# A change to a kernel

A Trainium2 kernel in raw Bass. Each change is traced through the code before it is run; then its result is given, and at the end why.

## The inputs

From the reference program:

~~~python
kernel_name = 'mk_adaln_ffn_d1_seqx_r8_192d27'
_drawn_inputs = setup_inputs
def setup_inputs(seed: int=0):
    np.random.seed(seed)
    _w = jnp.asarray
    def _rec_inputs():
        import jax
        import jax.numpy as jnp
        _rk = jax.random.key(seed)
        x = -7.109e-05 + 0.9999 * jax.random.normal(jax.random.fold_in(_rk, 1), (32, 32, 256), jnp.float32)
        _lenS = 32 - jax.random.randint(jax.random.fold_in(_rk, 7), (32,), 0, max(1, 32 // 4) + 1, jnp.int32)
        _lenS2 = 32 - jax.random.randint(jax.random.fold_in(_rk, 8), (32,), 0, max(1, 32 // 4) + 1, jnp.int32)
        itok_B_1_198 = jax.random.randint(jax.random.fold_in(_rk, 11), (32,), 1, 199, jnp.int32)
        return (x, itok_B_1_198)
    x, itok_B_1_198 = _rec_inputs()
    def _L0_cond_setup():
        import jax, jax.numpy as jnp
        import numpy as np
        B, C, T = (128, 32, 256)
        S, D = (200, 32)
        key = jax.random.key(seed)
        k1, k2, k3 = jax.random.split(key, 3)
        x = jax.random.normal(k1, (B, C, T), dtype=jnp.float32)
        conditions = jax.random.randint(k2, (B,), 0, S, dtype=jnp.int64)
        weights = jax.random.normal(k3, (S, C, D), dtype=jnp.float32) / jnp.sqrt(jnp.float32(C))
        return {'x': x, 'conditions': conditions, 'weights': weights}
    _L0_cond_all = _L0_cond_setup()
    _L0_cond_in = {k: v for k, v in _L0_cond_all.items() if k in ('weights',)}
    del _L0_cond_all
    def _L0_ffn_setup():
        import jax, jax.numpy as jnp
        import numpy as np
        H = 256
        E = 64
        I = 64
        SI = 64
        TOP_K = 8
        B, T = (2, 64)
        key = jax.random.key(seed)
        ks = jax.random.split(key, 8)
        s = 0.02
        return {'h': jax.random.normal(ks[0], (B, T, H), jnp.float32), 'gate_w': jax.random.normal(ks[1], (E, H), jnp.float32) * s, 'gu_w': jax.random.normal(ks[2], (E, 2 * I, H), jnp.float32) * s, 'dp_w': jax.random.normal(ks[3], (E, H, I), jnp.float32) * s, 'sh_gate_w': jax.random.normal(ks[4], (SI, H), jnp.float32) * s, 'sh_up_w': jax.random.normal(ks[5], (SI, H), jnp.float32) * s, 'sh_down_w': jax.random.normal(ks[6], (H, SI), jnp.float32) * s, 'sh_gate1_w': jax.random.normal(ks[7], (1, H), jnp.float32) * s}
    _L0_ffn_all = _L0_ffn_setup()
    _L0_ffn_in = {k: v for k, v in _L0_ffn_all.items() if k in ('gate_w', 'gu_w', 'dp_w', 'sh_gate_w', 'sh_up_w', 'sh_down_w', 'sh_gate1_w')}
    del _L0_ffn_all
    return {'x': x, 'itok_B_1_198': itok_B_1_198, 'L0_cond_weights': _L0_cond_in['weights'], 'L0_ffn_gate_w': _L0_ffn_in['gate_w'], 'L0_ffn_gu_w': _L0_ffn_in['gu_w'], 'L0_ffn_dp_w': _L0_ffn_in['dp_w'], 'L0_ffn_sh_gate_w': _L0_ffn_in['sh_gate_w'], 'L0_ffn_sh_up_w': _L0_ffn_in['sh_up_w'], 'L0_ffn_sh_down_w': _L0_ffn_in['sh_down_w'], 'L0_ffn_sh_gate1_w': _L0_ffn_in['sh_gate1_w']}
def setup_inputs(seed=0):
    import zlib
    import numpy as np
    out = dict(_drawn_inputs(seed))
    spreads = {}
    factors = {'L0_cond_weights': 8.0,
     'L0_ffn_gate_w': 8.0,
     'L0_ffn_gu_w': 8.0,
     'L0_ffn_dp_w': 8.0,
     'L0_ffn_sh_gate_w': 8.0,
     'L0_ffn_sh_up_w': 8.0,
     'L0_ffn_sh_down_w': 8.0,
     'L0_ffn_sh_gate1_w': 8.0}
    for name, (base, spread) in spreads.items():
        noise = np.random.default_rng([zlib.crc32(name.encode()), seed]).standard_normal(out[name].shape)
        drawn = base * np.exp(spread * noise) if base else spread * noise
        out[name] = jnp.asarray(drawn.astype(out[name].dtype))
    for name, factor in factors.items():
        out[name] = (out[name] * factor).astype(out[name].dtype)
    return out
~~~

## The kernel

This version passes the check below.

~~~python
from contextlib import ExitStack
import concourse.bass as bass
from concourse import mybir
BATCH, CHAN, TIME = 32, 32, 256
STATES, COND = 200, 32
TOKENS = BATCH * COND
HALF = TOKENS // 2
KC = TIME // 128
EXPERTS, INNER, TOP = 64, 64, 8
PAIRS = EXPERTS // 2
LOGITS = EXPERTS + 2
BLOCKS = TOKENS // 128
GROUPS = BATCH * CHAN // 128
SLOTS = 4
WARM_UP = 20
LAG = 3
def adaln_moe_kernel(nc, x, x_t, itok, cond_w, router_w, gu_w, dp_w, sh_gu_w, sh_dp_w, out_t):
    f32, f32r, i32 = mybir.dt.float32, mybir.dt.float32r, mybir.dt.int32
    ALU = mybir.AluOpType
    ACT = mybir.ActivationFunctionType
    AX = mybir.AxisListType
    routing_dram = nc.dram_tensor("routing_dram", (EXPERTS + 1, TOKENS), f32, kind="Internal").ap()
    PIECES = [(0, 0, slice(0, HALF)), (0, 1, slice(0, HALF)), (1, 0, slice(HALF, TOKENS)),
              (1, 1, slice(HALF, HALF + HALF // 2)), (1, 1, slice(HALF + HALF // 2, TOKENS))]
    ctx = ExitStack()
    with ctx:
        def sb(name, shape, dt=f32):
            return ctx.enter_context(nc.sbuf_tensor(name, shape, dt))
        def ps(name, shape, dt=f32):
            return ctx.enter_context(nc.psum_tensor(name, shape, dt))
        def sem(name):
            return ctx.enter_context(nc.semaphore(name))
        x_sb = sb("x_sb", [128, GROUPS, TIME])
        itok_sb = sb("itok_sb", [BATCH, 1], i32)
        table_row = sb("table_row", [BATCH, 1], i32)
        gathered = sb("gathered", [BATCH, CHAN * COND])
        turned = sb("turned", [CHAN, COND, BATCH])
        diag = sb("diag", [128, GROUPS, 128])
        h_hi = sb("h_hi", [128, KC, TOKENS], f32r)
        h_lo = sb("h_lo", [128, KC, TOKENS], f32r)
        rw_raw = sb("rw_raw", [128, KC, LOGITS])
        rw_hi = sb("rw_hi", [128, KC, LOGITS], f32r)
        rw_lo = sb("rw_lo", [128, KC, LOGITS], f32r)
        top8 = sb("top8", [128, BLOCKS, TOP])
        shifted = sb("shifted", [128, BLOCKS, 2, EXPERTS])
        small = sb("small", [128, 2, 4 * TOP + 4])
        denom = sb("denom", [128, 2, 8])
        recip = sb("recip", [128, 2, 8])
        route = sb("route", [128, BLOCKS, EXPERTS + 1])
        logit_t = sb("logit_t", [LOGITS, TOKENS])
        route_t = sb("route_t", [EXPERTS + 1, TOKENS])
        ident = sb("ident", [128, 128])
        gu_raw = sb("gu_raw", [128, 2, KC * 256])
        gu_hi = sb("gu_hi", [128, 2, KC * 256], f32r)
        gu_lo = sb("gu_lo", [128, 2, KC * 256], f32r)
        dp_raw = sb("dp_raw", [128, 2, TIME])
        dp_hi = sb("dp_hi", [128, 2, TIME], f32r)
        dp_lo = sb("dp_lo", [128, 2, TIME], f32r)
        route_bc = sb("route_bc", [128, 2, TOKENS])
        silu_sb = sb("silu_sb", [128, 2, HALF])
        inter = sb("inter", [128, SLOTS, HALF])
        inter_hi = sb("inter_hi", [128, SLOTS, HALF], f32r)
        inter_lo = sb("inter_lo", [128, SLOTS, HALF], f32r)
        sh_gu_raw = sb("sh_gu_raw", [128, KC * 128])
        sh_gu_hi = sb("sh_gu_hi", [128, KC * 128], f32r)
        sh_gu_lo = sb("sh_gu_lo", [128, KC * 128], f32r)
        sh_dp_raw = sb("sh_dp_raw", [128, TIME])
        sh_dp_hi = sb("sh_dp_hi", [128, TIME], f32r)
        sh_dp_lo = sb("sh_dp_lo", [128, TIME], f32r)
        sh_route_bc = sb("sh_route_bc", [INNER, TOKENS])
        sh_silu = sb("sh_silu", [INNER, 2, HALF])
        sh_inter = sb("sh_inter", [INNER, 2, HALF])
        sh_inter_parts = sb("sh_inter_parts", [128, 2, HALF], f32r)
        xt_sb = sb("xt_sb", [128, KC, TOKENS])
        out_sb = sb("out_sb", [128, KC, TOKENS])
        acc = ps("acc", [128, KC * 2, HALF])
        gate_ps = ps("gate_ps", [128, 2, HALF])
        up_ps = ps("up_ps", [128, 2, HALF])
        itok_in = sem("itok_in")
        x_in = sem("x_in")
        rw_in = sem("rw_in")
        xt_in = sem("xt_in")
        gu_in = [sem(f"gu_in{s}") for s in range(2)]
        dp_in = [sem(f"dp_in{s}") for s in range(2)]
        route_in = [sem(f"route_in{s}") for s in range(2)]
        route_first_in = [[sem(f"route_first_in{s}{h}") for h in range(2)] for s in range(2)]
        table_row_ready = sem("table_row_ready")
        gather_in = sem("gather_in")
        turned_ready = sem("turned_ready")
        diag_zero = sem("diag_zero")
        diag_ready = sem("diag_ready")
        ident_step = sem("ident_step")
        h_ps_ready = sem("h_ps_ready")
        h_hi_ready = sem("h_hi_ready")
        h_ready = sem("h_ready")
        rw_hi_ready = sem("rw_hi_ready")
        rw_ready = sem("rw_ready")
        logit_t_ps_ready = sem("logit_t_ps_ready")
        logit_t_ready = sem("logit_t_ready")
        logits_ready = sem("logits_ready")
        router_step = sem("router_step")
        shifted_ready = sem("shifted_ready")
        exp_ready = sem("exp_ready")
        route_ready = sem("route_ready")
        route_t_ps_ready = sem("route_t_ps_ready")
        route_t_ready = sem("route_t_ready")
        route_out = sem("route_out")
        gu_hi_ready = sem("gu_hi_ready")
        gu_ready = sem("gu_ready")
        dp_hi_ready = sem("dp_hi_ready")
        dp_ready = sem("dp_ready")
        gate_done = sem("gate_done")
        up_done = sem("up_done")
        silu_done = sem("silu_done")
        gated = sem("gated")
        weighted = sem("weighted")
        inter_hi_ready = sem("inter_hi_ready")
        inter_ready = sem("inter_ready")
        down_done = sem("down_done")
        sh_gu_in = sem("sh_gu_in")
        sh_dp_in = sem("sh_dp_in")
        sh_route_in = sem("sh_route_in")
        sh_gu_hi_ready = sem("sh_gu_hi_ready")
        sh_gu_ready = sem("sh_gu_ready")
        sh_dp_hi_ready = sem("sh_dp_hi_ready")
        sh_dp_ready = sem("sh_dp_ready")
        sh_gate_up_done = sem("sh_gate_up_done")
        sh_silu_done = sem("sh_silu_done")
        sh_gated = sem("sh_gated")
        sh_weighted = sem("sh_weighted")
        sh_inter_hi_ready = sem("sh_inter_hi_ready")
        sh_inter_ready = sem("sh_inter_ready")
        acc_done = sem("acc_done")
        out_ready = sem("out_ready")
        stored = sem("stored")
        block = ctx.enter_context(nc.Block())
        @block.sync
        def _(sp):
            sp.dma_start(itok_sb[:, :], itok).then_inc(itok_in, 16)
            sp.dma_start(x_sb[:, :, :], x.rearrange("(g p) t -> p g t", p=128)).then_inc(x_in, 16)
            sp.dma_start(rw_raw[:, :, :], router_w.rearrange("(k p) e -> p k e", p=128)).then_inc(rw_in, 16)
            def load_gu(p, s):
                sp.dma_start(gu_raw[:, s, :], gu_w[bass.ds(p, 1), :, :].rearrange("a p n -> (a p) n")
                             ).then_inc(gu_in[s], 16)
            def load_dp(p, s):
                sp.dma_start(dp_raw[:, s, :], dp_w[bass.ds(p, 1), :, :].rearrange("a p n -> (a p) n")
                             ).then_inc(dp_in[s], 16)
            sp.wait_ge(gather_in, 16)
            load_gu(0, 0)
            load_gu(1, 1)
            sp.dma_start(sh_gu_raw[:, :], sh_gu_w).then_inc(sh_gu_in, 16)
            load_dp(0, 0)
            load_dp(1, 1)
            sp.dma_start(sh_dp_raw[:, :], sh_dp_w).then_inc(sh_dp_in, 16)
            sp.wait_ge(gu_ready, 1)
            load_gu(2, 0)
            sp.wait_ge(gu_ready, 2)
            load_gu(3, 1)
            sp.wait_ge(dp_ready, 1)
            load_dp(2, 0)
            def store_route(half):
                n = slice(half * HALF, (half + 1) * HALF)
                sp.wait_ge(route_t_ready, half + 1)
                sp.dma_start(routing_dram[:, n], route_t[:, n]).then_inc(route_out, 16)
            def load_route(p, s, n, arrived):
                rows = routing_dram[bass.ds(p * 2, 2), n].rearrange("e (o n) -> e o n", o=1)
                sp.dma_start(route_bc[:, s, n], rows.to_broadcast([2, INNER, n.stop - n.start])
                             ).then_inc(arrived, 16)
            halves = [slice(0, HALF), slice(HALF, TOKENS)]
            store_route(0)
            sp.wait_ge(route_out, 16)
            load_route(0, 0, halves[0], route_first_in[0][0])
            store_route(1)
            load_route(1, 1, halves[0], route_first_in[1][0])
            sp.wait_ge(route_out, 32)
            load_route(0, 0, halves[1], route_first_in[0][1])
            load_route(1, 1, halves[1], route_first_in[1][1])
            sp.dma_start(sh_route_bc[:, :], routing_dram[EXPERTS:EXPERTS + 1, :].to_broadcast([INNER, TOKENS])
                         ).then_inc(sh_route_in, 16)
            def refill_route(i, s):
                sp.wait_ge(weighted, i * 4 + (2 * s + 2))
                load_route(i * 2 + (s + 2), s, slice(0, TOKENS), route_in[s])
            def refill_gu(i, s):
                sp.wait_ge(gu_ready, i * 2 + (s + 3))
                load_gu(i * 2 + (s + 4), s)
            def refill_dp(i, s):
                sp.wait_ge(dp_ready, i * 2 + (s + 2))
                load_dp(i * 2 + (s + 3), 1 - s)
            refill_route(0, 0)
            refill_gu(0, 0)
            refill_dp(0, 0)
            sp.dma_start(xt_sb[:, :, :], x_t.rearrange("(k p) n -> p k n", p=128)).then_inc(xt_in, 16)
            refill_route(0, 1)
            refill_gu(0, 1)
            refill_dp(0, 1)
            last = PAIRS // 2 - 2
            with sp.Fori(1, last) as i:
                for s in range(2):
                    refill_route(i, s)
                    refill_gu(i, s)
                    refill_dp(i, s)
            refill_route(last, 0)
            refill_dp(last, 0)
            refill_route(last, 1)
            for n, (half, k, cols) in enumerate(PIECES):
                sp.wait_ge(out_ready, n + 1)
                sp.dma_start(out_t[k * 128:k * 128 + 128, cols], out_sb[:, k, cols]).then_inc(stored, 16)
            sp.wait_ge(stored, 16 * len(PIECES))
        @block.gpsimd
        def _(pool):
            pool.memset(ident[:, :], 0.0).then_inc(ident_step, 1)
            pool.wait_ge(ident_step, 1)
            pool.affine_select(out=ident[:, :], in_=ident[:, :], compare_op=ALU.not_equal, fill=1.0,
                               base=0, pattern=[[-1, 128]], channel_multiplier=1).then_inc(ident_step, 1)
            pool.wait_ge(table_row_ready, 1)
            pool.indirect_dma_start(
                out=gathered[:, :], out_offset=None, in_=cond_w,
                in_offset=bass.IndirectOffsetOnAxis(ap=table_row[:, 0:1], axis=0),
                bounds_check=STATES - 1, oob_is_err=False).then_inc(gather_in, 16)
            def weight(i, j, first):
                s, half = j // 2, j % 2
                pool.wait_ge(gated, i * 4 + (j + 1))
                if first:
                    pool.wait_ge(route_first_in[s][half], 16)
                elif half == 0:
                    pool.wait_ge(route_in[s], i * 16)
                pool.tensor_tensor(inter[:, j, :], inter[:, j, :],
                                   route_bc[:, s, half * HALF:(half + 1) * HALF], ALU.mult
                                   ).then_inc(weighted, 1)
            for j in range(SLOTS):
                weight(0, j, True)
            pool.wait_ge(sh_route_in, 16)
            for half in range(2):
                pool.wait_ge(sh_gated, half + 1)
                pool.tensor_tensor(sh_inter[:, half, :], sh_inter[:, half, :],
                                   sh_route_bc[:, half * HALF:(half + 1) * HALF], ALU.mult
                                   ).then_inc(sh_weighted, 1)
            with pool.Fori(1, PAIRS // 2) as i:
                for j in range(SLOTS):
                    weight(i, j, False)
        @block.scalar
        def _(act):
            act.wait_ge(rw_in, 16)
            act.activation(rw_hi[:, :, :], rw_raw[:, :, :], ACT.Copy).then_inc(rw_hi_ready, 1)
            def split_gu(i, s, first):
                act.wait_ge(gu_in[s], i * 16 + 16)
                if not first:
                    act.wait_ge(up_done, i * 4 + (2 * s - 2))
                act.activation(gu_hi[:, s, :], gu_raw[:, s, :], ACT.Copy).then_inc(gu_hi_ready, 1)
            def split_dp(i, s, first):
                act.wait_ge(dp_in[s], i * 16 + 16)
                if not first:
                    act.wait_ge(down_done, i * 4 + (2 * s - 2))
                act.activation(dp_hi[:, s, :], dp_raw[:, s, :], ACT.Copy).then_inc(dp_hi_ready, 1)
            def silu(i, j, first):
                act.wait_ge(gate_done, i * 4 + (j + 1))
                if not (first and j < 2):
                    act.wait_ge(gated, i * 4 + (j - 1))
                act.activation(silu_sb[:, j % 2, :], gate_ps[:, j % 2, :], ACT.Silu).then_inc(silu_done, 1)
            def inter_split(i, j, first):
                act.wait_ge(weighted, i * 4 + (j + 1))
                if not first:
                    act.wait_ge(down_done, i * 4 + (j - 3))
                act.activation(inter_hi[:, j % SLOTS, :], inter[:, j % SLOTS, :], ACT.Copy
                               ).then_inc(inter_hi_ready, 1)
            def h_split(half):
                for k in range(KC):
                    act.wait_ge(h_ps_ready, 2 * half + k + 1)
                    act.activation(h_hi[:, k, half * HALF:(half + 1) * HALF], acc[:, 2 * k + half, :], ACT.Copy
                                   ).then_inc(h_hi_ready, 1)
            def logit_t_copy(half):
                act.wait_ge(logit_t_ps_ready, half + 1)
                act.activation(logit_t[:, half * HALF:(half + 1) * HALF], acc[0:LOGITS, half, :], ACT.Copy
                               ).then_inc(logit_t_ready, 1)
            def route_t_copy(half):
                act.wait_ge(route_t_ps_ready, half + 1)
                act.activation(route_t[:, half * HALF:(half + 1) * HALF], acc[0:EXPERTS + 1, half, :], ACT.Copy
                               ).then_inc(route_t_ready, 1)
            def router_exp(half):
                act.wait_ge(shifted_ready, half + 1)
                act.activation(small[:, half, :], small[:, half, :], ACT.Exp).then_inc(exp_ready, 1)
                act.activation(shifted[:, 4 * half:4 * half + 4, :, :], shifted[:, 4 * half:4 * half + 4, :, :],
                               ACT.Exp).then_inc(exp_ready, 1)
            def shared_split_gu():
                act.wait_ge(sh_gu_in, 16)
                act.activation(sh_gu_hi[:, :], sh_gu_raw[:, :], ACT.Copy).then_inc(sh_gu_hi_ready, 1)
            def shared_split_dp():
                act.wait_ge(sh_dp_in, 16)
                act.activation(sh_dp_hi[:, :], sh_dp_raw[:, :], ACT.Copy).then_inc(sh_dp_hi_ready, 1)
            def shared_silu(half):
                act.wait_ge(sh_gate_up_done, half + 1)
                act.activation(sh_silu[:, half, :], gate_ps[0:INNER, half, :], ACT.Silu).then_inc(sh_silu_done, 1)
            def shared_inter_split(half):
                act.wait_ge(sh_weighted, half + 1)
                act.activation(sh_inter_parts[0:INNER, half, :], sh_inter[:, half, :], ACT.Copy
                               ).then_inc(sh_inter_hi_ready, 1)
            h_split(0)
            split_gu(0, 0, True)
            h_split(1)
            split_gu(0, 1, True)
            logit_t_copy(0)
            shared_split_gu()
            logit_t_copy(1)
            split_dp(0, 0, True)
            split_dp(0, 1, True)
            router_exp(0)
            silu(0, 0, True)
            silu(0, 1, True)
            route_t_copy(0)
            split_gu(1, 0, False)
            silu(0, 2, True)
            router_exp(1)
            silu(0, 3, True)
            route_t_copy(1)
            shared_silu(0)
            shared_silu(1)
            shared_split_dp()
            def slot(i, j, first=False, end=False):
                silu(i, j, False)
                if j == 0:
                    split_gu(i, 1, False)
                if j == 2 and not end:
                    split_gu(i + 1, 0, False)
                if j >= LAG:
                    inter_split(i, j - LAG, False)
                else:
                    inter_split(i - 1, j - LAG + SLOTS, first)
                if j % 2 == 1:
                    split_dp(i, j // 2, False)
            inter_split(0, 0, True)
            for j in range(SLOTS):
                slot(1, j, first=True)
            for half in range(2):
                shared_inter_split(half)
            with act.Fori(2, PAIRS // 2 - 1) as i:
                for j in range(SLOTS):
                    slot(i, j)
            for j in range(SLOTS):
                slot(PAIRS // 2 - 1, j, end=True)
            for j in range(SLOTS - LAG, SLOTS):
                inter_split(PAIRS // 2 - 1, j, False)
        @block.vector
        def _(dve):
            dve.memset(diag[:, :, :], 0.0).then_inc(diag_zero, 1)
            dve.wait_ge(itok_in, 16)
            dve.tensor_scalar(table_row[:, :], itok_sb[:, :], 0.0, float(STATES - 1), ALU.max, ALU.min
                              ).then_inc(table_row_ready, 1)
            dve.wait_ge(gather_in, 16)
            dve.transpose(turned[:, :, :], gathered[:, :].rearrange("b (c d) -> b d c", d=COND)
                          ).then_inc(turned_ready, 1)
            dve.wait_ge(diag_zero, 1)
            dve.wait_ge(turned_ready, 1)
            by_place = turned[:, :, :].rearrange("c d (g j) -> c j g d", j=4)
            for half in range(2):
                g = slice(4 * half, 4 * half + 4)
                for j in range(4):
                    dve.tensor_copy(diag[32 * j:32 * j + 32, g, 32 * j:32 * j + 32], by_place[:, j, g, :]
                                    ).then_inc(diag_ready, 1)
            dve.wait_ge(rw_hi_ready, 1)
            dve.tensor_tensor(rw_lo[:, :, :], rw_raw[:, :, :], rw_hi[:, :, :].bitcast(f32), ALU.subtract
                              ).then_inc(rw_ready, 1)
            def h_split(half):
                hs = slice(half * HALF, (half + 1) * HALF)
                for k in range(KC):
                    dve.wait_ge(h_hi_ready, 2 * half + k + 1)
                    dve.tensor_tensor(h_lo[:, k, hs], acc[:, 2 * k + half, :], h_hi[:, k, hs].bitcast(f32),
                                      ALU.subtract).then_inc(h_ready, 1)
            def split_gu(i, s):
                dve.wait_ge(gu_hi_ready, i * 2 + (s + 1))
                dve.tensor_tensor(gu_lo[:, s, :], gu_raw[:, s, :], gu_hi[:, s, :].bitcast(f32), ALU.subtract
                                  ).then_inc(gu_ready, 1)
            def split_dp(i, s):
                dve.wait_ge(dp_hi_ready, i * 2 + (s + 1))
                dve.tensor_tensor(dp_lo[:, s, :], dp_raw[:, s, :], dp_hi[:, s, :].bitcast(f32), ALU.subtract
                                  ).then_inc(dp_ready, 1)
            def gate(i, j, first):
                dve.wait_ge(silu_done, i * 4 + (j + 1))
                dve.wait_ge(up_done, i * 4 + (j + 1))
                if not first:
                    dve.wait_ge(inter_ready, i * 4 + (j - 3))
                dve.tensor_tensor(inter[:, j, :], silu_sb[:, j % 2, :], up_ps[:, j % 2, :], ALU.mult
                                  ).then_inc(gated, 1)
            def inter_split(i, j):
                dve.wait_ge(inter_hi_ready, i * 4 + (j + 1))
                dve.tensor_tensor(inter_lo[:, j, :], inter[:, j, :], inter_hi[:, j, :].bitcast(f32), ALU.subtract
                                  ).then_inc(inter_ready, 1)
            steps = [0]
            def step(ins):
                steps[0] += 1
                ins.then_inc(router_step, 1)
            def router_shift(half):
                b4 = slice(4 * half, 4 * half + 4)
                logits = acc[:, 2 + half, 0:4 * LOGITS].rearrange("p (b e) -> p b e", b=4)
                dve.wait_ge(logits_ready, half + 1)
                for b in range(4):
                    step(dve.max(top8[:, 4 * half + b, :], logits[:, b, 0:EXPERTS]))
                step(dve.tensor_scalar(small[:, half, 4 * TOP:4 * TOP + 4], logits[:, :, EXPERTS], -1.0, None,
                                       ALU.mult))
                dve.wait_ge(router_step, steps[0] - 1)
                for b in range(4):
                    step(dve.match_replace(shifted[:, 4 * half + b, 1, :], top8[:, 4 * half + b, :],
                                           logits[:, b, 0:EXPERTS], -3.0e38))
                step(dve.tensor_tensor(small[:, half, 0:4 * TOP].rearrange("p (b e) -> p b e", b=4),
                                       top8[:, b4, :], top8[:, b4, 0:1].to_broadcast([128, 4, TOP]), ALU.subtract))
                step(dve.tensor_tensor(shifted[:, b4, 0, :], logits[:, :, 0:EXPERTS],
                                       top8[:, b4, 0:1].to_broadcast([128, 4, EXPERTS]), ALU.subtract))
                dve.wait_ge(router_step, steps[0])
                dve.tensor_tensor(shifted[:, b4, 1, :], shifted[:, b4, 1, :],
                                  top8[:, b4, 0:1].to_broadcast([128, 4, EXPERTS]), ALU.subtract
                                  ).then_inc(shifted_ready, 1)
            def router_normalise(half):
                b4 = slice(4 * half, 4 * half + 4)
                dve.wait_ge(exp_ready, 2 * half + 1)
                step(dve.tensor_reduce(denom[:, half, 0:4],
                                       small[:, half, 0:4 * TOP].rearrange("p (b e) -> p b e", b=4), AX.X, ALU.add))
                step(dve.tensor_scalar(denom[:, half, 4:8], small[:, half, 4 * TOP:4 * TOP + 4], 1.0, None, ALU.add))
                dve.wait_ge(router_step, steps[0])
                step(dve.reciprocal(recip[:, half, :], denom[:, half, :]))
                dve.wait_ge(exp_ready, 2 * half + 2)
                step(dve.tensor_tensor(route[:, b4, 0:EXPERTS], shifted[:, b4, 0, :], shifted[:, b4, 1, :],
                                       ALU.subtract))
                dve.wait_ge(router_step, steps[0])
                dve.tensor_copy(route[:, b4, EXPERTS], recip[:, half, 4:8]).then_inc(route_ready, 1)
                dve.tensor_tensor(route[:, b4, 0:EXPERTS], route[:, b4, 0:EXPERTS],
                                  recip[:, half, 0:4].rearrange("p (b e) -> p b e", e=1)
                                  .to_broadcast([128, 4, EXPERTS]), ALU.mult).then_inc(route_ready, 1)
            def shared_split_gu():
                dve.wait_ge(sh_gu_hi_ready, 1)
                dve.tensor_tensor(sh_gu_lo[:, :], sh_gu_raw[:, :], sh_gu_hi[:, :].bitcast(f32), ALU.subtract
                                  ).then_inc(sh_gu_ready, 1)
            def shared_split_dp():
                dve.wait_ge(sh_dp_hi_ready, 1)
                dve.tensor_tensor(sh_dp_lo[:, :], sh_dp_raw[:, :], sh_dp_hi[:, :].bitcast(f32), ALU.subtract
                                  ).then_inc(sh_dp_ready, 1)
            def shared_gate(half):
                dve.wait_ge(sh_silu_done, half + 1)
                dve.tensor_tensor(sh_inter[:, half, :], sh_silu[:, half, :], gate_ps[INNER:128, half, :], ALU.mult
                                  ).then_inc(sh_gated, 1)
            def shared_inter_split(half):
                dve.wait_ge(sh_inter_hi_ready, half + 1)
                dve.tensor_tensor(sh_inter_parts[INNER:128, half, :], sh_inter[:, half, :],
                                  sh_inter_parts[0:INNER, half, :].bitcast(f32), ALU.subtract
                                  ).then_inc(sh_inter_ready, 1)
            h_split(0)
            split_gu(0, 0)
            h_split(1)
            split_gu(0, 1)
            shared_split_gu()
            router_shift(0)
            split_dp(0, 0)
            split_dp(0, 1)
            router_normalise(0)
            gate(0, 0, True)
            gate(0, 1, True)
            router_shift(1)
            gate(0, 2, True)
            split_gu(1, 0)
            router_normalise(1)
            gate(0, 3, True)
            shared_gate(0)
            shared_gate(1)
            shared_split_dp()
            def slot(i, j, end=False):
                gate(i, j, False)
                if j == 0:
                    split_gu(i, 1)
                if j == 2 and not end:
                    split_gu(i + 1, 0)
                if j >= LAG:
                    inter_split(i, j - LAG)
                else:
                    inter_split(i - 1, j - LAG + SLOTS)
                if j % 2 == 1:
                    split_dp(i, j // 2)
            inter_split(0, 0)
            for j in range(SLOTS):
                slot(1, j)
            for half in range(2):
                shared_inter_split(half)
            with dve.Fori(2, PAIRS // 2 - 1) as i:
                for j in range(SLOTS):
                    slot(i, j)
            for j in range(SLOTS):
                slot(PAIRS // 2 - 1, j, end=True)
            for j in range(SLOTS - LAG, SLOTS):
                inter_split(PAIRS // 2 - 1, j)
            dve.wait_ge(xt_in, 16)
            for half, k, cols in PIECES:
                dve.wait_ge(acc_done, 2 * half + k + 1)
                dve.tensor_tensor(out_sb[:, k, cols], acc[:, 2 * k + half, cols.start - half * HALF:cols.stop - half * HALF],
                                  xt_sb[:, k, cols], ALU.add).then_inc(out_ready, 1)
        @block.tensor
        def _(pe):
            def passes(out, w_hi, w_lo, m_hi, m_lo, start, stop):
                pe.matmul(out, w_hi, m_hi, start=start, stop=False)
                pe.matmul(out, w_hi, m_lo, start=False, stop=False)
                return pe.matmul(out, w_lo, m_hi, start=False, stop=stop)
            def condition(half):
                pe.wait_ge(diag_ready, 4 * half + 4)
                for k in range(KC):
                    for g in range(GROUPS // 2):
                        gg = half * (GROUPS // 2) + g
                        mm = pe.matmul(acc[:, 2 * k + half, g * 128:g * 128 + 128],
                                       x_sb[:, gg, k * 128:k * 128 + 128], diag[:, gg, :], start=True, stop=True)
                    mm.then_inc(h_ps_ready, 1)
            def logits(half):
                for k in range(KC):
                    pe.wait_ge(h_ready, 2 * half + k + 1)
                    n = slice(half * HALF, (half + 1) * HALF)
                    mm = passes(acc[0:LOGITS, half, :], rw_hi[:, k, :], rw_lo[:, k, :], h_hi[:, k, n], h_lo[:, k, n],
                                k == 0, k == KC - 1)
                mm.then_inc(logit_t_ps_ready, 1)
            def logits_transpose(half):
                pe.wait_ge(logit_t_ready, half + 1)
                for b in range(4):
                    n = slice((4 * half + b) * 128, (4 * half + b + 1) * 128)
                    mm = pe.transpose(acc[:, 2 + half, b * LOGITS:(b + 1) * LOGITS], logit_t[:, n],
                                      ident[0:LOGITS, 0:LOGITS])
                mm.then_inc(logits_ready, 1)
            def route_transpose(half):
                pe.wait_ge(route_ready, 2 * half + 2)
                for b in range(4):
                    mm = pe.transpose(acc[0:EXPERTS + 1, half, b * 128:b * 128 + 128],
                                      route[:, 4 * half + b, :], ident[:, :])
                mm.then_inc(route_t_ps_ready, 1)
            def product(i, j, part, bank, done):
                s, half = j // 2, j % 2
                for k in range(KC):
                    w = slice(k * 256 + part * 128, k * 256 + part * 128 + 128)
                    n = slice(half * HALF, (half + 1) * HALF)
                    mm = passes(bank[:, half, :], gu_hi[:, s, w], gu_lo[:, s, w], h_hi[:, k, n], h_lo[:, k, n],
                                k == 0, k == KC - 1)
                mm.then_inc(done, 1)
            def gate_up(i, j, first):
                if j % 2 == 0:
                    pe.wait_ge(gu_ready, i * 2 + (j // 2 + 1))
                if not (first and j < 2):
                    pe.wait_ge(gated, i * 4 + (j - 1))
                product(i, j, 0, gate_ps, gate_done)
                product(i, j, 1, up_ps, up_done)
            def shared_gate_up(half):
                pe.wait_ge(gated, half + 3)
                n = slice(half * HALF, (half + 1) * HALF)
                for k in range(KC):
                    w = slice(k * 128, k * 128 + 128)
                    mm = passes(gate_ps[:, half, :], sh_gu_hi[:, w], sh_gu_lo[:, w], h_hi[:, k, n], h_lo[:, k, n],
                                k == 0, k == KC - 1)
                mm.then_inc(sh_gate_up_done, 1)
            def shared_down(half):
                pe.wait_ge(sh_inter_ready, half + 1)
                for k in range(KC):
                    w, out = slice(k * 128, k * 128 + 128), acc[:, 2 * k + half, :]
                    pe.matmul(out, sh_dp_hi[:, w], sh_inter_parts[:, half, :], start=False, stop=False)
                    pe.matmul(out, sh_dp_lo[0:INNER, w], sh_inter_parts[0:INNER, half, :], start=False, stop=False)
            def down(i, j, first, last=False):
                s, half = j // 2, j % 2
                if half == 0:
                    pe.wait_ge(dp_ready, i * 2 + (s + 1))
                pe.wait_ge(inter_ready, i * 4 + (j + 1))
                for k in range(KC):
                    w = slice(k * 128, k * 128 + 128)
                    mm = passes(acc[:, 2 * k + half, :], dp_hi[:, s, w], dp_lo[:, s, w],
                                inter_hi[:, j, :], inter_lo[:, j, :], first and s == 0, last)
                    if last:
                        mm.then_inc(acc_done, 1)
                if not last:
                    mm.then_inc(down_done, 1)
            pe.wait_ge(ident_step, 2)
            with pe.Fori(0, WARM_UP // 4) as _:
                for _ in range(4):
                    pe.matmul(gate_ps[:, 0, 0:128], ident[:, :], ident[:, :], start=True, stop=True)
            pe.wait_ge(x_in, 16)
            condition(0)
            condition(1)
            pe.wait_ge(rw_ready, 1)
            logits(0)
            logits(1)
            logits_transpose(0)
            pe.wait_ge(gu_ready, 1)
            product(0, 0, 0, gate_ps, gate_done)
            logits_transpose(1)
            product(0, 0, 1, up_ps, up_done)
            gate_up(0, 1, True)
            route_transpose(0)
            gate_up(0, 2, True)
            gate_up(0, 3, True)
            pe.wait_ge(sh_gu_ready, 1)
            route_transpose(1)
            shared_gate_up(0)
            shared_gate_up(1)
            for j in range(SLOTS):
                if j < 2:
                    pe.wait_ge(sh_gated, j + 1)
                gate_up(1, j, False)
                down(0, j, True)
            with pe.Fori(2, PAIRS // 2) as i:
                for j in range(SLOTS):
                    gate_up(i, j, False)
                    down(i - 1, j, False)
            pe.wait_ge(sh_dp_ready, 1)
            for half in range(2):
                shared_down(half)
            for half in range(2):
                down(PAIRS // 2 - 1, half, False)
                down(PAIRS // 2 - 1, 2 + half, False, last=True)
def kernel(x, itok_B_1_198, L0_cond_weights, L0_ffn_gate_w, L0_ffn_gu_w, L0_ffn_dp_w, L0_ffn_sh_gate_w,
           L0_ffn_sh_up_w, L0_ffn_sh_down_w, L0_ffn_sh_gate1_w):
    import numpy as np
    import concourse.bacc as bacc
    from concourse.bass_utils import run_bass_kernel_spmd
    x, gu, dp = np.asarray(x), np.asarray(L0_ffn_gu_w), np.asarray(L0_ffn_dp_w)
    sh_gate, sh_up, sh_down = map(np.asarray, (L0_ffn_sh_gate_w, L0_ffn_sh_up_w, L0_ffn_sh_down_w))
    f32 = gu.dtype
    gu_all = gu.reshape(PAIRS, 2, 2, INNER, KC, 128).transpose(0, 5, 4, 2, 1, 3).reshape(
        PAIRS, 128, KC * 256)
    sh_gu = np.stack([w.reshape(INNER, KC, 128).transpose(2, 1, 0) for w in (sh_gate, sh_up)], axis=2)
    dp_all = dp.reshape(PAIRS, 2, TIME, INNER).transpose(0, 1, 3, 2).reshape(PAIRS, 128, TIME)
    router = np.zeros((TIME, LOGITS), f32)
    router[:, :EXPERTS] = np.asarray(L0_ffn_gate_w).T
    router[:, EXPERTS] = np.asarray(L0_ffn_sh_gate1_w)[0]
    arrays = {
        "x": np.ascontiguousarray(x.reshape(BATCH * CHAN, TIME)),
        "x_t": np.ascontiguousarray(x.reshape(TOKENS, TIME).T),
        "itok": np.ascontiguousarray(itok_B_1_198).reshape(BATCH, 1),
        "cond_w": np.ascontiguousarray(np.asarray(L0_cond_weights).reshape(STATES, CHAN * COND)),
        "router_w": router,
        "gu_w": np.ascontiguousarray(gu_all),
        "dp_w": np.ascontiguousarray(dp_all),
        "sh_gu_w": np.ascontiguousarray(sh_gu).reshape(128, KC * 128),
        "sh_dp_w": np.concatenate([sh_down.T, sh_down.T]),
    }
    nc = bacc.Bacc("TRN2", target_bir_lowering=False, num_devices=1)
    args = [nc.dram_tensor(f"in_{n}", a.shape, mybir.dt.from_np(a.dtype), kind="ExternalInput").ap()
            for n, a in arrays.items()]
    out = nc.dram_tensor("out_t", (TIME, TOKENS), mybir.dt.from_np(x.dtype), kind="ExternalOutput").ap()
    adaln_moe_kernel(nc, *args, out)
    r = run_bass_kernel_spmd(nc, [{f"in_{n}": a for n, a in arrays.items()}], core_ids=[0])
    return np.ascontiguousarray(r.results[0]["out_t"].T).reshape(x.shape)
~~~

## The check

Each version is built for the chip and then run in the instruction-level simulator with its race detector on. The run must end, and the outputs must be finite and agree with the reference within bounds. A version can fail by a data race, a semaphore race, a deadlock, NaN or inf, wrong values, a read of memory that it has not written, or a refusal by the build. The simulator fills memory that was never written with NaN and refuses most reads of bytes that still belong to an earlier tile.

## Change 1, to the kernel above

~~~diff
--- before.py
+++ after.py
@@ -13,6 +13,7 @@
 GROUPS = BATCH * CHAN // 128
 SLOTS = 4
 WARM_UP = 20
+UNITS = 2 * PAIRS
 LAG = 3
 def adaln_moe_kernel(nc, x, x_t, itok, cond_w, router_w, gu_w, dp_w, sh_gu_w, sh_dp_w, out_t):
     f32, f32r, i32 = mybir.dt.float32, mybir.dt.float32r, mybir.dt.int32
@@ -77,7 +78,7 @@
         gate_ps = ps("gate_ps", [128, 2, HALF])
         up_ps = ps("up_ps", [128, 2, HALF])
         itok_in = sem("itok_in")
-        x_in = sem("x_in")
+        x_in = [sem(f"x_in{h}") for h in range(2)]
         rw_in = sem("rw_in")
         xt_in = sem("xt_in")
         gu_in = [sem(f"gu_in{s}") for s in range(2)]
@@ -137,15 +138,21 @@
         @block.sync
         def _(sp):
             sp.dma_start(itok_sb[:, :], itok).then_inc(itok_in, 16)
-            sp.dma_start(x_sb[:, :, :], x.rearrange("(g p) t -> p g t", p=128)).then_inc(x_in, 16)
             sp.dma_start(rw_raw[:, :, :], router_w.rearrange("(k p) e -> p k e", p=128)).then_inc(rw_in, 16)
+            def load_x(half):
+                g = GROUPS // 2
+                sp.dma_start(x_sb[:, half * g:half * g + g, :],
+                             x[half * HALF:half * HALF + HALF, :].rearrange("(g p) t -> p g t", p=128)
+                             ).then_inc(x_in[half], 16)
             def load_gu(p, s):
                 sp.dma_start(gu_raw[:, s, :], gu_w[bass.ds(p, 1), :, :].rearrange("a p n -> (a p) n")
                              ).then_inc(gu_in[s], 16)
             def load_dp(p, s):
                 sp.dma_start(dp_raw[:, s, :], dp_w[bass.ds(p, 1), :, :].rearrange("a p n -> (a p) n")
                              ).then_inc(dp_in[s], 16)
+            load_x(0)
             sp.wait_ge(gather_in, 16)
+            load_x(1)
             load_gu(0, 0)
             load_gu(1, 1)
             sp.dma_start(sh_gu_raw[:, :], sh_gu_w).then_inc(sh_gu_in, 16)
@@ -454,8 +461,8 @@
             gate(0, 1, True)
             router_shift(1)
             gate(0, 2, True)
+            router_normalise(1)
             split_gu(1, 0)
-            router_normalise(1)
             gate(0, 3, True)
             shared_gate(0)
             shared_gate(1)
@@ -485,8 +492,8 @@
             for j in range(SLOTS - LAG, SLOTS):
                 inter_split(PAIRS // 2 - 1, j)
             dve.wait_ge(xt_in, 16)
-            for half, k, cols in PIECES:
-                dve.wait_ge(acc_done, 2 * half + k + 1)
+            for n, (half, k, cols) in enumerate(PIECES):
+                dve.wait_ge(acc_done, n + 1)
                 dve.tensor_tensor(out_sb[:, k, cols], acc[:, 2 * k + half, cols.start - half * HALF:cols.stop - half * HALF],
                                   xt_sb[:, k, cols], ALU.add).then_inc(out_ready, 1)
         @block.tensor
@@ -496,6 +503,7 @@
                 pe.matmul(out, w_hi, m_lo, start=False, stop=False)
                 return pe.matmul(out, w_lo, m_hi, start=False, stop=stop)
             def condition(half):
+                pe.wait_ge(x_in[half], 16)
                 pe.wait_ge(diag_ready, 4 * half + 4)
                 for k in range(KC):
                     for g in range(GROUPS // 2):
@@ -552,7 +560,7 @@
                     w, out = slice(k * 128, k * 128 + 128), acc[:, 2 * k + half, :]
                     pe.matmul(out, sh_dp_hi[:, w], sh_inter_parts[:, half, :], start=False, stop=False)
                     pe.matmul(out, sh_dp_lo[0:INNER, w], sh_inter_parts[0:INNER, half, :], start=False, stop=False)
-            def down(i, j, first, last=False):
+            def down(i, j, first):
                 s, half = j // 2, j % 2
                 if half == 0:
                     pe.wait_ge(dp_ready, i * 2 + (s + 1))
@@ -560,16 +568,27 @@
                 for k in range(KC):
                     w = slice(k * 128, k * 128 + 128)
                     mm = passes(acc[:, 2 * k + half, :], dp_hi[:, s, w], dp_lo[:, s, w],
-                                inter_hi[:, j, :], inter_lo[:, j, :], first and s == 0, last)
-                    if last:
-                        mm.then_inc(acc_done, 1)
-                if not last:
-                    mm.then_inc(down_done, 1)
+                                inter_hi[:, j, :], inter_lo[:, j, :], first and s == 0, False)
+                mm.then_inc(down_done, 1)
+            def last_down(half):
+                for k in range(KC):
+                    w = slice(k * 128, k * 128 + 128)
+                    pieces = 2 if (half, k) == (1, KC - 1) else 1
+                    pe.wait_ge(dp_ready, PAIRS - 1)
+                    pe.wait_ge(inter_ready, UNITS - 3 + half)
+                    passes(acc[:, 2 * k + half, :], dp_hi[:, 0, w], dp_lo[:, 0, w],
+                           inter_hi[:, half, :], inter_lo[:, half, :], False, False)
+                    pe.wait_ge(dp_ready, PAIRS)
+                    pe.wait_ge(inter_ready, UNITS - 1 + half)
+                    for c in range(pieces):
+                        n = slice(c * HALF // pieces, (c + 1) * HALF // pieces)
+                        passes(acc[:, 2 * k + half, n], dp_hi[:, 1, w], dp_lo[:, 1, w],
+                               inter_hi[:, 2 + half, n], inter_lo[:, 2 + half, n], False, c == pieces - 1
+                               ).then_inc(acc_done, 1)
             pe.wait_ge(ident_step, 2)
             with pe.Fori(0, WARM_UP // 4) as _:
                 for _ in range(4):
                     pe.matmul(gate_ps[:, 0, 0:128], ident[:, :], ident[:, :], start=True, stop=True)
-            pe.wait_ge(x_in, 16)
             condition(0)
             condition(1)
             pe.wait_ge(rw_ready, 1)
@@ -601,8 +620,7 @@
             for half in range(2):
                 shared_down(half)
             for half in range(2):
-                down(PAIRS // 2 - 1, half, False)
-                down(PAIRS // 2 - 1, 2 + half, False, last=True)
+                last_down(half)
 def kernel(x, itok_B_1_198, L0_cond_weights, L0_ffn_gate_w, L0_ffn_gu_w, L0_ffn_dp_w, L0_ffn_sh_gate_w,
            L0_ffn_sh_up_w, L0_ffn_sh_down_w, L0_ffn_sh_gate1_w):
     import numpy as np
~~~

### Trace

1. The hunks, in order.
- `UNITS = 2 * PAIRS` = 64, a new constant.
- `x_in` becomes two semaphores, `x_in0` and `x_in1`.
- SP: the whole `x_sb` load is removed. `load_x(half)` writes `x_sb[:, 4h:4h+4, :]`; half 0 is issued before `sp.wait_ge(gather_in, 16)`, half 1 after.
- DVE: `router_normalise(1)` moves ahead of `split_gu(1, 0)`; touches `exp_ready`, `gu_ready`, `route_ready`.
- DVE epilogue: the wait becomes `acc_done >= n + 1` for the five `PIECES`; it reads `acc`.
- PE: `condition(half)` waits on `x_in[half]`; the single `x_in` wait is removed.
- PE: `down` loses `last`; `last_down(half)` writes `acc[:, 2k+half, ...]`, waits on `dp_ready` and `inter_ready`, increments `acc_done`, and splits (half 1, k 1) into two column pieces.
- PE tail: `last_down(0)`, `last_down(1)` replace four `down` calls.

2. The x loads. `x` is [1024, 256] and HALF = 512. Half 0 covers rows 0..511, rearranged with p = 128 into 4 groups; the destination is `x_sb[:, 0:4, :]`, shape [128, 4, 256]. Half 1 covers rows 512..1023 into groups 4..7. `condition(half)` reads `x_sb[:, gg, ...]` with gg = 4·half + g, so 0..3 and 4..7. Each semaphore has one DMA and is waited on at 16. Does `load_x(1)` sit behind something that needs PE? `gather_in` needs `table_row_ready`, which needs `itok_in` and DVE only. `pe.wait_ge(x_in[half], 16)` covers both reads, with no cycle.

3. The DVE swap: can it deadlock? DVE now runs `gate(0,2)`, `router_normalise(1)`, `split_gu(1,0)`, `gate(0,3)`. `router_normalise(1)` waits `exp_ready` 3 and 4, from ACT `router_exp(1)`. ACT's order is `split_gu(1,0)`, `silu(0,2)`, `router_exp(1)`.
- ACT `split_gu(1,0)` needs `gu_in[0] >= 32` (SP `load_gu(2,0)` after `gu_ready >= 1`) and `up_done >= 2` (PE `gate_up(0,1)`).
- `silu(0,2)` needs `gate_done >= 3`; PE `gate_up(0,2)` needs `gu_ready >= 2` and `gated >= 1`, both from earlier DVE work.
- `router_exp(1)` needs `shifted_ready >= 2` from `router_shift(1)`, earlier on DVE.

None needs `gu_ready = 3`. Its consumers are PE `gate_up(1,0)` and SP `refill_gu(0,0)`, and both come after the routing work. The chain has no loop.

4. The swap: new neighbours. `router_normalise(1)` writes `denom`, `recip` and `route` half 1, with its own `router_step` waits unchanged; `steps[0]` counts the same since neither moved call crosses another `step`. `gate(0,2)` before it writes `inter[:, 2]`, a separate buffer. `split_gu(1,0)` writes `gu_lo[:, 0]` behind `gu_hi_ready >= 3`, whose ACT producer waited `up_done >= 2`, the last PE read of slot 0. `gu_ready` is still incremented in the order (0,0), (0,1), (1,0). Every access keeps its guard.

5. `last_down` waits against the old ones, with i = 15. Old `down(15,0)`: `dp_ready >= 31`, `inter_ready >= 61`. New: PAIRS−1 = 31, UNITS−3+0 = 61. Old `down(15,2)`: 32 and 63; new: 32 and UNITS−1 = 63. Half 1: old 62 and 64; new 62 and 64. DVE produces 16·4 = 64 `inter_ready` increments and 32 `dp_ready` increments, so the highest waits are reachable. Slots `half` and `2 + half` of `inter_hi`/`inter_lo` match j, and `dp` slots 0 and 1 match s.

6. `down_done` loses the increments of `down(15,0)` and `down(15,1)`; its total drops from 62 to 60 (i = 0..14, four each). ACT's highest waits are `split_dp(15,1)`: 60 + 0 = 60, and `inter_split(15,3)`: 60 + 0 = 60. Both are met by the loop's last trip, `down(14,3)`. No wait is stranded.

7. Accumulation flags and counts. Every `last_down` matmul has `start=False` on banks that `down(0, j, True)` started for s = 0. The two pieces write columns 0..255 and 256..511 of `acc[:, 3]`, with the same slices of `inter_hi[:, 3]`; the sums equal the old ones. `acc_done` rises once for (0,0), (0,1), (1,0) and twice for (1,1), five in all, in the order of `PIECES`. `stop` is False on the first piece. The Trainium skill (PSUM — Partial Sum Buffer) states that on hardware `last_mm` has no observable effect and that hardware allows a synchronised read in the middle of a group. Values and counts agree.

8. Pieces n = 0..2. DVE reads `acc[:, 0]` after count 1, `acc[:, 2]` after count 2, `acc[:, 1]` after count 3. Each `acc` index is 512 fp32 = 2 KiB, one bank. The Trainium skill (TensorE: Matmul & The Clock Gate) states that matmuls complete in program order, so each increment covers the earlier writes to its bank. After count 1, PE writes only banks 2, 1, 3; after count 2, banks 1 and 3; after count 3, bank 3. These three reads never share a bank with a running matmul.

9. Piece n = 3. `PIECES[3]` is (1, 1, 512..768). DVE executes `dve.wait_ge(acc_done, 4)` and then reads `acc[:, 3, 0:256]`. Count 4 comes from the last matmul of piece c = 0. The next PE instructions are the three matmuls of c = 1, writing `acc[:, 3, 256:512]` on all 128 partitions. Does anything hold them until DVE's read ends, or hold DVE until they end? No `pe.wait_ge` lies between the two `passes` calls in `for c in range(pieces)`, PE never waits on `out_ready`, and DVE's wait for count 5 comes only at n = 4. Before the change both n = 3 and n = 4 waited for 2·1+1+1 = 4, the final write of the bank.

The bytes are disjoint, but the bank and all four quadrants are the same. The PSUM page cited in step 7 states that a TensorE write and a VectorE read on one bank and quadrant collide even on disjoint columns, raising `PSUM_COLLISION`, and that guards must go by bank, not address. The DVE read of bank 3 and the c = 1 matmuls are unordered on every schedule: a PSUM bank conflict.

10. Piece n = 4 and the stores. DVE reads `acc[:, 3, 256:512]` after count 5, when PE has finished. SP waits `out_ready >= n + 1` per piece as before, and `stored` reaches 80. Nothing further fails here.

11. Weighing. The split x load, the DVE reorder, the rewritten waits and the lowered `down_done` total all close, and no tensor or space is new to the build. The fault found is step 9: DVE's read of `acc[:, 3, 0:256]` is released at `acc_done = 4` while PE still writes the other half of that bank, and no semaphore orders the two. The remaining doubt is whether the race detector tracks PSUM by bank or only by byte; the check lists a PSUM bank conflict as a data race. The forecast is a failure at the end of the run by a data race on PSUM bank 3 of `acc`.

Verdict before the run: it fails with a data race (chance of passing: 14 in 100).

### Result

The version failed with a data race.

~~~text
PsumBankConflict: PSUM bank conflict (core 0): DVE READ(acc) and the earlier PE WRITE(acc) both use PSUM bank 3, partitions 0-31, and nothing orders them: the earlier instruction is PE instruction #1239 and engine DVE is only synchronized with PE instructions through #1236.
Prior Instruction I-1122 :  PE Matmult out=[dt.float32@acc_set+1792:[[2048, 128], [1, 256]]] in=[dt.float32r@inter_hi_set+1792:[[2048, 128], [1, 256]], dt.float32r@dp_lo_set+384:[[512, 128], [1, 128]]] start_tensor_calc=False stop_tensor_calc=True tile_size=(128, 128) tile_position=(0, 0)  update:S[acc_done]++1
Current Instruction I-719 : DVE TensorTensor wait:S[acc_done]>=4 out=[dt.float32@out_sb_set+1536:[[2048, 128], [1, 256]]] in=[dt.float32@acc_set+1536:[[2048, 128], [1, 256]], dt.float32@xt_sb_set+1536:[[2048, 128], [1, 256]]] op=AluOpType.add  update:S[out_ready]++1
~~~

## Trying a fix

Step 9 found it: PE #1239 writes `acc_set+1792`, columns 256..511 of bank 3, while DVE's read at `acc_set+1536` knows PE only through #1236, count 4. Both bank-3 reads need count 5; waiting on DVE keeps PE's two pieces and adds no wait there.

~~~diff
--- before.py
+++ after.py
@@ -494,5 +494,5 @@
             dve.wait_ge(xt_in, 16)
             for n, (half, k, cols) in enumerate(PIECES):
-                dve.wait_ge(acc_done, n + 1)
+                dve.wait_ge(acc_done, len(PIECES) if (half, k) == (1, KC - 1) else n + 1)
                 dve.tensor_tensor(out_sb[:, k, cols], acc[:, 2 * k + half, cols.start - half * HALF:cols.stop - half * HALF],
                                   xt_sb[:, k, cols], ALU.add).then_inc(out_ready, 1)
~~~

`PIECES[3]` and `PIECES[4]` now wait for 5, the total that PE raises, so both reads follow the last write to bank 3. The first three waits stay 1, 2 and 3, each on its own finished bank. PE waits for none of these reads, so no cycle arises. The remaining risk is a hidden fault, such as columns 0..255 being read after only the second piece carried `stop=True`, or one in the split x load; both look sound. Chance of passing: 92 in 100.

The patched version passed the check.

The pass confirms that ordering both reads of bank 3 after PE's second piece removes the reported conflict, in the simulator; the patched version was not run on a chip. It is a cure. It gives up the overlap of DVE's read of columns 0..255 with the second piece; both PE pieces remain. The fears about `stop` and the split x load did not come true.

## Why change 1 failed

The deciding rule comes from the Trainium skill (PSUM — Partial Sum Buffer): guard PSUM by bank and quadrant, not by address. The page measured a TensorE write against a VectorE read raising the error, mostly with wrong reads, so a run on a chip would be harmed whenever the two overlap (not run). Before the change, `2 * half + k + 1` made both reads wait for the last PE write of the bank.

The trace in hindsight. One clause of step 11 is false: the printed check names a data race but does not list a PSUM bank conflict as one; only the result files it there. Step 9 decided the case: it tied the count to piece c = 0, found no `pe.wait_ge` before piece c = 1, and applied the bank rule to disjoint columns. The result settles the doubt of step 11: for two different engines in PSUM, the detector reports by bank and partition range, not by byte. The patched version keeps the split x load, the DVE reorder and the two PE pieces, and its pass agrees with steps 2 to 7 for the simulator.

To carry over. When a matmul output is split into column pieces so that evacuation can start early, check whether the piece being read shares a 2 KiB PSUM bank and quadrant with a piece still being written. The reader's wait must cover the last matmul into that bank and quadrant, even where the columns are disjoint, unless the later matmuls themselves wait for the read.
